# A change to a kernel

A Trainium2 kernel in Tile for eight cores. Each change is traced through the code before it is run; then its result is given, and at the end why.

## The inputs

From the reference program:

~~~python
kernel_name = 'mk_adj_resnorm_d2_adj_128_bdc0b7'
~~~

The reference program's inputs, by name, type and shape, before any split over the cores:

~~~text
x: bfloat16 [32, 512, 128]
adj: bfloat16 [512, 512]
L0_gnn_weight_1: bfloat16 [128, 128, 7]
L1_gnn_w3_w: bfloat16 [128, 256]
L1_gnn_w3_b: bfloat16 [128]
L1_gnn_u3_w: bfloat16 [128, 128]
L1_gnn_u3_b: bfloat16 [128]
L1_gnn_w4_w: bfloat16 [128, 256]
L1_gnn_w4_b: bfloat16 [128]
L1_gnn_w5_w: bfloat16 [128, 256]
L1_gnn_w5_b: bfloat16 [128]
L1_gnn_u5_w: bfloat16 [128, 128]
L1_gnn_u5_b: bfloat16 [128]
~~~

## The kernel

This version passes the check below.

~~~python
import concourse.bass as bass
import concourse.tile as tile
from concourse import mybir
from concourse.libnrt import PhysicalAddress, get_dma_mask_from_physical, logical_to_physical_core_id
from concourse.masks import make_identity
ACT = mybir.ActivationFunctionType
ALU = mybir.AluOpType
BF = mybir.dt.bfloat16
F32 = mybir.dt.float32
NB = 4
T = 4
FLIPS = 3
SKEW = 0.65
def input_shard_spec():
    return {"x": (("core_a", "core_b", "hbm"), None, None)}
class Plan:
    HOP = 0.17
    def __init__(self):
        self.ops = []
    def add(self, engine, dur, prio, deps, fn, lag=0.0):
        self.ops.append((engine, dur, prio, tuple(deps), fn, lag))
        return len(self.ops) - 1
    def source(self, at):
        self.ops.append((None, at, 0.0, (), None, 0.0))
        return len(self.ops) - 1
    def order(self):
        end = {i: op[1] for i, op in enumerate(self.ops) if op[0] is None}
        left = [i for i, op in enumerate(self.ops) if op[0] is not None]
        free, placed = {}, []
        while left:
            best = {}
            for i in left:
                engine, _, prio, deps, _, _ = self.ops[i]
                if all(d in end for d in deps):
                    start = max([free.get(engine, 0.0)] + [end[d] + self.HOP for d in deps])
                    best.setdefault(engine, []).append((start, prio, i))
            pick = None
            for engine, cands in best.items():
                first = min(c[0] for c in cands)
                c = min((c for c in cands if c[0] <= first + 0.02), key=lambda c: (c[1], c[2]))
                if pick is None or c[0] < pick[0]:
                    pick = c
            start, _, i = pick
            engine, dur = self.ops[i][:2]
            free[engine] = start + dur
            end[i] = start + dur + self.ops[i][5]
            placed.append((start, i))
            left.remove(i)
        placed.sort()
        return [self.ops[i][4] for _, i in placed]
def kernel(tc, ins, outs):
    nc = tc.nc
    x, adj, w = ins["x"], ins["adj"], ins["L0_gnn_weight_1"]
    out = outs[0]
    with (
        tc.sbuf_pool(name="const", bufs=1) as cp,
        tc.sbuf_pool(name="work", bufs=1) as wp,
        tc.psum_pool(name="ps", bufs=1) as pp,
    ):
        ones = cp.tile([128, 512], BF, name="ones")
        nc.vector.memset(ones[:], 1.0)
        ident = cp.tile([128, 128], BF, name="ident")
        make_identity(nc, ident[:])
        nident = cp.tile([128, 128], BF, name="nident")
        nc.vector.tensor_scalar(nident[:], ident[:], -1.0, None, ALU.mult)
        cmat = cp.tile([128, 128], BF, name="cmat")
        nc.vector.tensor_scalar(cmat[:], ident[:], 1.0 / 128, None, ALU.subtract)
        mhalf = cp.tile([128, T], F32, name="mhalf")
        nc.vector.memset(mhalf[:], -0.5)
        warm = cp.tile([1, 1], F32, name="warm")
        nc.scalar.activation(warm[:], ones[0:1, 0:1], ACT.Sigmoid)
        one = ones[0:1, 0:1]
        at = cp.tile([128, T, 512], BF, name="at")
        xt = cp.tile([128, NB, 512], BF, name="xt")
        w_sb = cp.tile([128, 128, 7], BF, name="w_sb")
        nc.scalar.dma_start(out=w_sb[:], in_=w[:, :, :])
        nc.sync.dma_start_transpose(out=xt[:, 0:1], in_=x[0])
        nc.sync.dma_start_transpose(out=at[:, :, 0:256], in_=adj[0:256, :])
        nc.sync.dma_start_transpose(out=at[:, :, 256:512], in_=adj[256:512, :])
        for b in range(1, NB):
            nc.sync.dma_start_transpose(out=xt[:, b : b + 1], in_=x[b])
        w3 = cp.tile([128, 256], BF, name="w3")
        w4 = cp.tile([128, 256], BF, name="w4")
        w5 = cp.tile([128, 256], BF, name="w5")
        u3 = cp.tile([128, 128], BF, name="u3")
        u5 = cp.tile([128, 128], BF, name="u5")
        for t_, nm in ((w4, "w4_w"), (u3, "u3_w"), (w3, "w3_w"), (w5, "w5_w"), (u5, "u5_w")):
            nc.sync.dma_start(out=t_[:], in_=ins["L1_gnn_" + nm][:, :])
        brow = cp.tile([1, 5, 128], BF, name="brow")
        for i, nm in enumerate(("w3_b", "w4_b", "w5_b", "u3_b", "u5_b")):
            nc.gpsimd.dma_start(out=brow[:, i], in_=ins["L1_gnn_" + nm][:].rearrange("(a c) -> a c", a=1))
        wu = pp.tile([128, 512], F32, name="wu", tag="A3", bufs=1)
        for i in range(9):
            nc.tensor.matmul(wu[:], lhsT=ones[:, 0:128], rhs=ones[:], start=True, stop=True)
        wm = cp.tile([128, 4, 128], F32, name="wm")
        wsum = cp.tile([128, 4], F32, name="wsum")
        wmean = cp.tile([128, 4], F32, name="wmean")
        wc = cp.tile([128, 4, 128], BF, name="wc")
        for k in (3, 2, 1, 0):
            nc.vector.scalar_tensor_tensor(
                wm[:, k], w_sb[:, :, k], 1.0, w_sb[:, :, k + 3] if k else ident[:], ALU.mult, ALU.add, accum_out=wsum[:, k : k + 1]
            )
            nc.vector.tensor_scalar(wmean[:, k : k + 1], wsum[:, k : k + 1], 1.0 / 128, None, ALU.mult)
            nc.vector.tensor_scalar(wc[:, k], wm[:, k], wmean[:, k : k + 1], None, ALU.subtract)
        wps = pp.tile([128, 4, 128], F32, name="wps", tag="B3", bufs=1)
        def wmm(o, terms):
            for i, (l, r) in enumerate(terms):
                nc.tensor.matmul(o, lhsT=l, rhs=r, start=(i == 0), stop=(i == len(terms) - 1))
        def halves(t_, i_):
            return [(t_[:, 0:128], i_[:]), (t_[:, 128:256], i_[:])]
        wmm(wps[:, 0], halves(w4, ident))
        wmm(wps[:, 1], halves(w3, ident) + halves(w4, nident))
        wmm(wps[:, 2], halves(w5, ident))
        wmm(wps[:, 3], [(u3[:], ident[:])])
        lw = cp.tile([128, 5, 128], BF, name="lw")
        nc.vector.tensor_copy(lw[:, 0:4], wps[:])
        ups = pp.tile([128, 136], F32, name="ups", tag="A3", bufs=1)
        wmm(ups[:, 0:128], [(u5[:], ident[:])])
        for i, (a, c) in enumerate(((1, 3), (0, 3), (2, 4))):
            wmm(ups[:, 128 + i : 129 + i], [(brow[:, a], one), (brow[:, c], one)])
        nc.vector.tensor_copy(lw[:, 4], ups[:, 0:128])
        bias = cp.tile([128, 3], F32, name="bias")
        nc.vector.tensor_copy(bias[:], ups[:, 128:131])
        W4, D34, W5, U3, U5 = (lw[:, i] for i in range(5))
        every = cp.tile([128, 8, NB, T * 128], BF, name="every")
        mine = [cp.tile([128, T, 128], BF, name=f"mine{b}") for b in range(NB)]
        ops = Plan()
        PE, AC, DV, PO = "PE", "ACT", "DVE", "POOL"
        st = [{} for _ in range(NB)]
        def bank(b, which, nm, dt=F32, shape=(128, T, 128)):
            return pp.tile(list(shape), dt, name=f"{nm}_{b}", tag=f"{which}{b}", bufs=1)
        def work(b, tag, nm, shape=(128, 512), dt=BF, bufs=2):
            return wp.tile(list(shape), dt, name=f"{nm}_{b}", tag=f"{tag}{b}", bufs=bufs)
        def rms(b, h, ps, dst, nm, prio, dep, on_act):
            s = st[b]
            def sq():
                ss = s["ss" + nm] = work(b, f"ss{h}", "ss" + nm, (128, 2), F32)
                src = ps()
                if not on_act:
                    y = s["y" + nm] = work(b, f"y{h}", "y" + nm, (128, 2, 128), F32)
                    nc.vector.tensor_copy(y[:], src[:])
                for t in range(2):
                    junk = work(b, f"junk{h}", f"junk{nm}_{t}", (128, 128), bufs=1)
                    if on_act:
                        nc.scalar.activation(junk[:], src[:, t], ACT.Square, scale=128.0**-0.5, accum_out=ss[:, t : t + 1])
                    else:
                        nc.vector.scalar_tensor_tensor(junk[:], y[:, t], 1.0 / 128, y[:, t], ALU.mult, ALU.mult, accum_out=ss[:, t : t + 1])
            def pw():
                rs = s["rs" + nm] = work(b, f"rs{h}", "rs" + nm, (128, 2), F32)
                ss = s["ss" + nm]
                nc.gpsimd.tensor_scalar(ss[:], ss[:], 1e-5, None, ALU.add)
                nc.gpsimd.tensor_tensor(rs[:], ss[:], mhalf[:, 0:2], ALU.pow)
            def scl():
                rs, src, d = s["rs" + nm], ps(), dst()
                for t in range(2):
                    if on_act:
                        nc.scalar.activation(d[:, t], src[:, t], ACT.Copy, scale=rs[:, t : t + 1])
                    else:
                        nc.vector.tensor_scalar(d[:, t], s["y" + nm][:, t], rs[:, t : t + 1], None, ALU.mult)
            e = AC if on_act else DV
            o1 = ops.add(e, 0.51 if on_act else 0.87, prio, [dep], sq)
            o2 = ops.add(PO, 0.8, prio, [o1], pw)
            return ops.add(e, 0.51 if on_act else 0.4, prio, [o2], scl)
        def graph(b):
            s = st[b]
            pos = [b * SKEW]
            def pe(dur, deps, fn):
                o = ops.add(PE, dur, pos[0], deps, fn)
                pos[0] += dur
                return o
            def on(e, dur, deps, fn):
                return ops.add(e, dur, pos[0], deps, fn)
            ev = {}
            halves_done = []
            for k in (3, 2, 1, 0):
                parts = [(("A", "B")[k % 2], 0, T)] if k else [("A", 0, 2), ("B", 2, 4)]
                done = []
                for which, lo, hi in parts:
                    key = f"s{k}{lo}"
                    def mmx(k=k, which=which, lo=lo, hi=hi, key=key):
                        ps = s[key] = bank(b, which, key, shape=(128, hi - lo, 128))
                        for t in range(lo, hi):
                            nc.tensor.matmul(ps[:, t - lo], lhsT=xt[:, b, t * 128 : (t + 1) * 128], rhs=wc[:, k], start=(t == lo), stop=(k == 3), skip_group_check=True)
                    def mma(k=k, lo=lo, hi=hi, key=key):
                        ps, prev = s[key], s["sn"]
                        for t in range(lo, hi):
                            for q in range(T):
                                nc.tensor.matmul(ps[:, t - lo], lhsT=at[:, q, t * 128 : (t + 1) * 128], rhs=prev[:, q], start=False, stop=(q == T - 1), skip_group_check=True)
                    war = [ev[j] for j in (2, 1) if j in ev and (("A", "B")[j % 2] == which)]
                    o = pe(0.066 * (hi - lo), [x_ready[b]] + war, mmx)
                    if k < 3:
                        o = pe(0.264 * (hi - lo), [o, ev[k + 1]], mma)
                    done.append(o)
                def evict(k=k):
                    sn = work(b, "sn", f"sn{k}", (128, T, 128))
                    (nc.scalar.copy if b % 2 else nc.vector.tensor_copy)(sn[:], s[f"s{k}0"][:])
                    s["sn"] = sn
                if k:
                    ev[k] = on(AC if b % 2 else DV, 0.48 if b % 2 else 0.6, done, evict)
                else:
                    halves_done = done
            hn0 = s["hn"] = work(b, "hn", "hn0", (128, T, 128))
            n0 = rms(b, 0, lambda: s["s00"], lambda: hn0[:, 0:2], "a0", pos[0], halves_done[0], True)
            n1 = rms(b, 1, lambda: s["s02"], lambda: hn0[:, 2:4], "a1", pos[0], halves_done[1], False)
            def flip(src, nm):
                ps = s["tp"] = bank(b, "B", "tp" + nm, BF)
                for t in range(T):
                    nc.tensor.transpose(ps[:, t], src[:, t], ident[:])
            f0 = pe(0.264, [n0, n1], lambda: flip(hn0, "x"))
            def ev0():
                hT = s["h"] = s["x2"] = cp.tile([128, 512], BF, name=f"x2t{b}")
                nc.vector.tensor_copy(hT[:], s["tp"][:].rearrange("p t c -> p (t c)"))
            h_ready = on(DV, 0.33, [f0], ev0)
            hn_ready = n1
            n_ready = [n0, n1]
            for step in range(5):
                nm = str(step)
                last = step == 4
                if last:
                    def qadd():
                        q = s["q"] = work(b, "q", "q", bufs=1)
                        nc.gpsimd.tensor_tensor(q[:], s["h"][:], s["x2"][:], ALU.add)
                    o_q = on(PO, 1.1, [h_ready], qadd)
                def mm_m(nm=nm):
                    ps = s["mp"] = bank(b, "A", "m" + nm, shape=(128, 512))
                    for q in range(T):
                        nc.tensor.matmul(ps[:], lhsT=s["hn"][:, q], rhs=at[:, q], start=(q == 0), stop=(q == T - 1))
                def ev_m(nm=nm):
                    m = s["m"] = work(b, "ms", "ms" + nm)
                    nc.scalar.copy(m[:], s["mp"][:])
                def mm_u(nm=nm):
                    ps = s["rz"] = bank(b, "B", "rz" + nm, shape=(128, 512))
                    nc.tensor.matmul(ps[:], lhsT=U3, rhs=s["h"][:], start=True, stop=False, skip_group_check=True)
                def mm_r():
                    nc.tensor.matmul(s["rz"][:], lhsT=W4, rhs=s["m"][:], start=False, stop=True, skip_group_check=True)
                def a_r(nm=nm):
                    r = s["r"] = work(b, "r", "r" + nm)
                    nc.scalar.activation(r[:], s["rz"][:], ACT.Sigmoid, bias=bias[:, 0:1])
                def mm_z():
                    nc.tensor.matmul(s["rz"][:], lhsT=D34, rhs=s["m"][:], start=False, stop=True, skip_group_check=True)
                def a_z(nm=nm):
                    z = s["z"] = work(b, "z", "z" + nm)
                    nc.scalar.activation(z[:], s["rz"][:], ACT.Sigmoid, bias=bias[:, 1:2])
                def v_rh(nm=nm):
                    rh = s["rh"] = work(b, "rh", "rh" + nm)
                    nc.vector.tensor_tensor(rh[:], s["r"][:], s["h"][:], ALU.mult)
                def mm_w5(nm=nm):
                    ps = s["hv"] = bank(b, "A", "hv" + nm, shape=(128, 512))
                    nc.tensor.matmul(ps[:], lhsT=W5, rhs=s["m"][:], start=True, stop=False)
                def mm_u5():
                    nc.tensor.matmul(s["hv"][:], lhsT=U5, rhs=s["rh"][:], start=False, stop=True)
                def a_g(nm=nm):
                    g = s["g"] = work(b, "g", "g" + nm)
                    nc.scalar.activation(g[:], s["hv"][:], ACT.Tanh, bias=bias[:, 2:3])
                o_m = pe(1.052, n_ready, mm_m)
                o_em = on(AC, 0.478, [o_m], ev_m)
                o_u = pe(0.263, [h_ready], mm_u)
                o_r = pe(0.263, [o_em, o_u], mm_r)
                o_ar = on(AC, 0.571, [o_r], a_r)
                o_w5 = pe(0.263, [o_em], mm_w5)
                o_z = pe(0.263, [o_ar], mm_z)
                o_rh = on(DV, 0.335, [o_ar], v_rh)
                o_u5 = pe(0.263, [o_w5, o_rh], mm_u5)
                o_g = on(AC, 0.571, [o_u5], a_g)
                o_az = on(AC, 0.571, [o_z], a_z)
                if step == FLIPS and b == NB - 1:
                    def mark():
                        nc.vector.tensor_copy(every[:, 0, :, 0:1], s["rh"][:, 0:NB].unsqueeze(2))
                    on(DV, 0.07, [o_rh], mark)
                if not last:
                    def v_d(nm=nm):
                        d = s["d"] = work(b, "d", "d" + nm)
                        nc.vector.tensor_tensor(d[:], s["g"][:], s["h"][:], ALU.subtract)
                    def v_e(nm=nm):
                        e = s["e"] = work(b, "e", "e" + nm)
                        nc.vector.tensor_tensor(e[:], s["d"][:], s["z"][:], ALU.mult)
                    def v_h(nm=nm):
                        h = work(b, "h", "h" + nm)
                        nc.vector.tensor_tensor(h[:], s["h"][:], s["e"][:], ALU.add)
                        s["h"] = h
                    def v_n(nm=nm):
                        h = s["hn"] = work(b, "hn", "hn" + nm, (128, T, 128))
                        nc.vector.tensor_copy(h[:], s["tp"][:])
                    o_d = on(DV, 0.335, [o_g], v_d)
                    o_e = on(DV, 0.335, [o_d, o_az], v_e)
                    h_ready = on(DV, 0.335, [o_e], v_h)
                    if step < FLIPS:
                        def d_n(nm=nm):
                            h = s["hn"] = work(b, "hn", "hn" + nm, (128, T, 128))
                            nc.sync.dma_start_transpose(out=h[:], in_=s["h"][:])
                        n_ready = [ops.add("SP", 0.5, pos[0], [h_ready], d_n, lag=1.9)]
                        continue
                    f = pe(0.264, [h_ready], lambda nm=nm: flip(s["h"][:].rearrange("p (t c) -> p t c", t=T), "h" + nm))
                    n_ready = [on(DV, 0.331, [f], v_n)]
                    continue
                def v_zh():
                    d = s["d"] = work(b, "d", "zh")
                    nc.vector.tensor_tensor(d[:], s["z"][:], s["h"][:], ALU.mult)
                def v_q2():
                    q = s["q2"] = work(b, "q2", "q2", bufs=1)
                    nc.vector.tensor_tensor(q[:], s["q"][:], s["d"][:], ALU.subtract)
                def v_zg():
                    e = s["e"] = work(b, "e", "zg")
                    nc.vector.tensor_tensor(e[:], s["z"][:], s["g"][:], ALU.mult)
                def v_f():
                    f = s["f"] = work(b, "f", "f", bufs=1)
                    nc.vector.tensor_tensor(f[:], s["q2"][:], s["e"][:], ALU.add)
                o_zh = on(DV, 0.335, [o_az], v_zh)
                o_q2 = on(DV, 0.335, [o_zh, o_q], v_q2)
                o_zg = on(DV, 0.335, [o_g, o_az], v_zg)
                o_f = on(DV, 0.335, [o_zg, o_q2], v_f)
                for h in range(2):
                    def fin(h=h):
                        ps = s[f"fp{h}"] = bank(b, "AB"[h], f"fp{h}", shape=(128, 2, 128))
                        for t in range(2):
                            nc.tensor.matmul(ps[:, t], lhsT=s["f"][:, 256 * h + t : 256 * h + 256 : 2], rhs=cmat[:], start=(t == 0), stop=True, skip_group_check=True)
                    o_fp = pe(0.132, [o_f], fin)
                    rms(b, h, lambda h=h: s[f"fp{h}"], lambda h=h: mine[b][:, 2 * h : 2 * h + 2], f"f{h}", pos[0], o_fp, h == 0)
        x_ready = [ops.source(13.2 + 0.3 * b) for b in range(NB)]
        for b in range(NB):
            graph(b)
        with tc.manual_schedule(engines={mybir.EngineType.PE, mybir.EngineType.Activation, mybir.EngineType.DVE}):
            for fn in ops.order():
                fn()
        o_view = out[:, :, :].rearrange("(r b) (h p t) c -> p r b h (t c)", b=NB, h=2, t=2)
        own = out[0:NB].rearrange("b (h p t) c -> p b h (t c)", h=2, t=2)
        for b in range(NB):
            with tc.collective(replica_groups=[list(range(8))], shared_outs=[every[:, :, b]], sems=1, stream=b) as cc:
                (recv,) = cc.sems
                for arm in tc.SwitchCoreId([mybir.EngineType.Pool, mybir.EngineType.SP], n=128):
                    rank = arm.logical % 8
                    root = PhysicalAddress.from_phys(logical_to_physical_core_id(arm.logical - rank, arm.node_id_4), arm.node_id_4)
                    if rank:
                        cc.remote_dma(every[:, rank, b], mine[b][:].rearrange("p t c -> p (t c)"), remote_sem=recv, pid=root.pnc, routing_id=root.rid,
                                      dma_engine_mask=get_dma_mask_from_physical(arm.pa.phys, root.phys))
                    else:
                        cc.wait_entry_barrier(synchronizes=[every[:, :, b]])
                        n = 0
                        for r in range(1, 8):
                            peer = PhysicalAddress.from_phys(logical_to_physical_core_id(arm.logical + r, arm.node_id_4), arm.node_id_4)
                            n += get_dma_mask_from_physical(peer.phys, arm.pa.phys).bit_count()
                        cc.wait_inc(recv, n, acquire=[every[:, :, b]])
                        nc.sync.dma_start(out=own[:, b], in_=mine[b][:].rearrange("p (h t) c -> p h (t c)", h=2))
                        for h in range(2):
                            nc.sync.dma_start(out=o_view[:, 1:8, b, h], in_=every[:, 1:8, b, 256 * h : 256 * h + 256])
~~~

## The check

Each version is built for the chip and then run in the instruction-level simulator with its race detector on. The run must end, and the outputs must be finite and agree with the reference within bounds. A version can fail by a data race, a semaphore race, a deadlock, NaN or inf, wrong values, a read of memory that it has not written, or a refusal by the build. The simulator fills memory that was never written with NaN and refuses most reads of bytes that still belong to an earlier tile. Tile gives a tile its slot at its first write; tiles of one tag take their slots in the order in which the code first writes them, while other ready work may be reordered; a deadlock over slots is found when the kernel is built.

## Change 1, to the kernel above

~~~diff
--- before.py
+++ after.py
@@ -10,44 +10,31 @@
 NB = 4
 T = 4
 FLIPS = 3
-SKEW = 0.65
+ORDER = """
+6 8 7 9 113 10* 111 11 112* 218 14 12 116 13* 114 16 15 115 17 18 119 216 21* 19 117 217* 22 321 20* 118* 323 221 219 322* 23 326 220 120 324 123 124
+222 325 125* 329 121 223* 224 26 226 225 27 227 228 31 231 24 229 327 25 232 230* 28 29 328 122 233 30 331 332 126 33 236 336* 127 34 237 234 337 128
+32 35 330 235* 131 37 36 338 333* 129 132 241 238 130* 38 239 334 136 39 240 133 134 40 43 243 135 242 335 244 246 137 138 339 245 341 141 247 340*
+139 248 41 342* 140 249 142 343 250 42 253 143 344 346 144 345 44 46 145 45 148 348 347 349 48 351 47 49 350 251 51 352 50 353 146 354 252 52 355 358
+53 147 254 256 54 255 149 151 55 150 58 258 257 259 153 261 152 154 260 356 155 262 156 56 263 157 357 264 158 361 265 57 359 159 268 360 59 163 160
+60 61 363 362 364 63 366 62 64 365 266 65 367 66 368 161 267* 369 269 67 162 271 370 373 68 270 164 166 69 165 272 273 70 73 276 274 168 167 275 169
+171 371 277 170 278 279 71 372* 280 172 374 173 72 376 283 174 375 76 74 175 178 378 75 377 379 381 281 78 380 79 282 382 77 176 80 383 384 81 82 284
+385 177 286 83 388 285 84 179 181 87 180 90 288 85 289 183 86* 287 182 290 184 88 185 292 291 187 386 89 293 186 294 93 91 387 297 188 300 92 295 189
+389 296 391 192 390 94 95 190 98 96 393 298 97 397 99 191* 100 394 101 392 395 299* 193 396 102 398 301 194 107 399 103 303 108* 302 195 196 104 198
+305 304 109 197 400 306 308 401 200 406 403 402 307 199 201 309 404 110* 311 105 310 203 312 202 405* 313 317 314 106 409 407 318 204 315 206 408 205
+319 207 410 316* 411 208 414 212 209* 412 320* 413 415 210 416 213 417 214 418 211 423 419 424 215 420 425 421 426* 422*
+"""
 def input_shard_spec():
     return {"x": (("core_a", "core_b", "hbm"), None, None)}
 class Plan:
-    HOP = 0.17
     def __init__(self):
         self.ops = []
-    def add(self, engine, dur, prio, deps, fn, lag=0.0):
-        self.ops.append((engine, dur, prio, tuple(deps), fn, lag))
+    def add(self, engine, dur, deps, fn, lag=0.0, alt=None):
+        self.ops.append((engine, dur, tuple(deps), fn, lag, alt))
         return len(self.ops) - 1
-    def source(self, at):
-        self.ops.append((None, at, 0.0, (), None, 0.0))
-        return len(self.ops) - 1
-    def order(self):
-        end = {i: op[1] for i, op in enumerate(self.ops) if op[0] is None}
-        left = [i for i, op in enumerate(self.ops) if op[0] is not None]
-        free, placed = {}, []
-        while left:
-            best = {}
-            for i in left:
-                engine, _, prio, deps, _, _ = self.ops[i]
-                if all(d in end for d in deps):
-                    start = max([free.get(engine, 0.0)] + [end[d] + self.HOP for d in deps])
-                    best.setdefault(engine, []).append((start, prio, i))
-            pick = None
-            for engine, cands in best.items():
-                first = min(c[0] for c in cands)
-                c = min((c for c in cands if c[0] <= first + 0.02), key=lambda c: (c[1], c[2]))
-                if pick is None or c[0] < pick[0]:
-                    pick = c
-            start, _, i = pick
-            engine, dur = self.ops[i][:2]
-            free[engine] = start + dur
-            end[i] = start + dur + self.ops[i][5]
-            placed.append((start, i))
-            left.remove(i)
-        placed.sort()
-        return [self.ops[i][4] for _, i in placed]
+    def emit(self):
+        for word in ORDER.split():
+            op = self.ops[int(word.rstrip("*"))]
+            op[3](op[5][0] if word.endswith("*") else op[0])
 def kernel(tc, ins, outs):
     nc = tc.nc
     x, adj, w = ins["x"], ins["adj"], ins["L0_gnn_weight_1"]
@@ -61,15 +48,12 @@
         nc.vector.memset(ones[:], 1.0)
         ident = cp.tile([128, 128], BF, name="ident")
         make_identity(nc, ident[:])
-        nident = cp.tile([128, 128], BF, name="nident")
-        nc.vector.tensor_scalar(nident[:], ident[:], -1.0, None, ALU.mult)
         cmat = cp.tile([128, 128], BF, name="cmat")
         nc.vector.tensor_scalar(cmat[:], ident[:], 1.0 / 128, None, ALU.subtract)
         mhalf = cp.tile([128, T], F32, name="mhalf")
         nc.vector.memset(mhalf[:], -0.5)
         warm = cp.tile([1, 1], F32, name="warm")
         nc.scalar.activation(warm[:], ones[0:1, 0:1], ACT.Sigmoid)
-        one = ones[0:1, 0:1]
         at = cp.tile([128, T, 512], BF, name="at")
         xt = cp.tile([128, NB, 512], BF, name="xt")
         w_sb = cp.tile([128, 128, 7], BF, name="w_sb")
@@ -79,16 +63,16 @@
         nc.sync.dma_start_transpose(out=at[:, :, 256:512], in_=adj[256:512, :])
         for b in range(1, NB):
             nc.sync.dma_start_transpose(out=xt[:, b : b + 1], in_=x[b])
-        w3 = cp.tile([128, 256], BF, name="w3")
-        w4 = cp.tile([128, 256], BF, name="w4")
-        w5 = cp.tile([128, 256], BF, name="w5")
-        u3 = cp.tile([128, 128], BF, name="u3")
-        u5 = cp.tile([128, 128], BF, name="u5")
-        for t_, nm in ((w4, "w4_w"), (u3, "u3_w"), (w3, "w3_w"), (w5, "w5_w"), (u5, "u5_w")):
-            nc.sync.dma_start(out=t_[:], in_=ins["L1_gnn_" + nm][:, :])
-        brow = cp.tile([1, 5, 128], BF, name="brow")
-        for i, nm in enumerate(("w3_b", "w4_b", "w5_b", "u3_b", "u5_b")):
-            nc.gpsimd.dma_start(out=brow[:, i], in_=ins["L1_gnn_" + nm][:].rearrange("(a c) -> a c", a=1))
+        wraw = cp.tile([128, 3, 2, 128], BF, name="wraw")
+        wnat = cp.tile([128, 5, 128], BF, name="wnat")
+        for i, nm in ((1, "w4_w"), (0, "w3_w"), (2, "w5_w")):
+            nc.sync.dma_start(out=wraw[:, i].rearrange("p a c -> p (a c)"), in_=ins["L1_gnn_" + nm][:, :])
+        nc.sync.dma_start(out=wnat[:, 3], in_=ins["L1_gnn_u3_w"][:, :])
+        nc.sync.dma_start(out=wnat[:, 4], in_=ins["L1_gnn_u5_w"][:, :])
+        bnat = cp.tile([16, 128], BF, name="bnat")
+        nc.gpsimd.memset(bnat[:], 0.0)
+        for i, nm in enumerate(("w4_b", "w3_b", "w5_b", "u3_b", "u5_b")):
+            nc.gpsimd.dma_start(out=bnat[i : i + 1], in_=ins["L1_gnn_" + nm][:].rearrange("(a c) -> a c", a=1))
         wu = pp.tile([128, 512], F32, name="wu", tag="A3", bufs=1)
         for i in range(9):
             nc.tensor.matmul(wu[:], lhsT=ones[:, 0:128], rhs=ones[:], start=True, stop=True)
@@ -102,226 +86,213 @@
             )
             nc.vector.tensor_scalar(wmean[:, k : k + 1], wsum[:, k : k + 1], 1.0 / 128, None, ALU.mult)
             nc.vector.tensor_scalar(wc[:, k], wm[:, k], wmean[:, k : k + 1], None, ALU.subtract)
-        wps = pp.tile([128, 4, 128], F32, name="wps", tag="B3", bufs=1)
-        def wmm(o, terms):
-            for i, (l, r) in enumerate(terms):
-                nc.tensor.matmul(o, lhsT=l, rhs=r, start=(i == 0), stop=(i == len(terms) - 1))
-        def halves(t_, i_):
-            return [(t_[:, 0:128], i_[:]), (t_[:, 128:256], i_[:])]
-        wmm(wps[:, 0], halves(w4, ident))
-        wmm(wps[:, 1], halves(w3, ident) + halves(w4, nident))
-        wmm(wps[:, 2], halves(w5, ident))
-        wmm(wps[:, 3], [(u3[:], ident[:])])
+        wsum32 = cp.tile([128, 2, 128], F32, name="wsum32")
+        nc.gpsimd.tensor_tensor(wsum32[:], wraw[:, 0:2, 0], wraw[:, 0:2, 1], ALU.add)
+        nc.gpsimd.tensor_copy(wnat[:, 0], wsum32[:, 1])
+        nc.gpsimd.tensor_tensor(wnat[:, 1], wsum32[:, 0], wsum32[:, 1], ALU.subtract)
+        nc.gpsimd.tensor_tensor(wnat[:, 2], wraw[:, 2, 0], wraw[:, 2, 1], ALU.add)
         lw = cp.tile([128, 5, 128], BF, name="lw")
-        nc.vector.tensor_copy(lw[:, 0:4], wps[:])
-        ups = pp.tile([128, 136], F32, name="ups", tag="A3", bufs=1)
-        wmm(ups[:, 0:128], [(u5[:], ident[:])])
-        for i, (a, c) in enumerate(((1, 3), (0, 3), (2, 4))):
-            wmm(ups[:, 128 + i : 129 + i], [(brow[:, a], one), (brow[:, c], one)])
-        nc.vector.tensor_copy(lw[:, 4], ups[:, 0:128])
+        nc.sync.dma_start_transpose(out=lw[:], in_=wnat[:].rearrange("p k c -> p (k c)"))
+        bT = cp.tile([128, 1, 16], BF, name="bT")
+        nc.sync.dma_start_transpose(out=bT[:], in_=bnat[:])
         bias = cp.tile([128, 3], F32, name="bias")
-        nc.vector.tensor_copy(bias[:], ups[:, 128:131])
+        nc.gpsimd.tensor_tensor(bias[:, 0:1], bT[:, 0, 0:1], bT[:, 0, 3:4], ALU.add)
+        nc.gpsimd.tensor_tensor(bias[:, 1:2], bT[:, 0, 1:2], bT[:, 0, 3:4], ALU.add)
+        nc.gpsimd.tensor_tensor(bias[:, 2:3], bT[:, 0, 2:3], bT[:, 0, 4:5], ALU.add)
         W4, D34, W5, U3, U5 = (lw[:, i] for i in range(5))
         every = cp.tile([128, 8, NB, T * 128], BF, name="every")
         mine = [cp.tile([128, T, 128], BF, name=f"mine{b}") for b in range(NB)]
         ops = Plan()
-        PE, AC, DV, PO = "PE", "ACT", "DVE", "POOL"
+        PE, AC, DV, PO, SP = "PE", "ACT", "DVE", "POOL", "SP"
         st = [{} for _ in range(NB)]
+        V, S = nc.vector, nc.scalar
+        def copy(e, dst, src):
+            (S.copy if e == AC else V.tensor_copy)(dst, src)
         def bank(b, which, nm, dt=F32, shape=(128, T, 128)):
             return pp.tile(list(shape), dt, name=f"{nm}_{b}", tag=f"{which}{b}", bufs=1)
         def work(b, tag, nm, shape=(128, 512), dt=BF, bufs=2):
             return wp.tile(list(shape), dt, name=f"{nm}_{b}", tag=f"{tag}{b}", bufs=bufs)
-        def rms(b, h, ps, dst, nm, prio, dep, on_act):
+        def rms(b, h, ps, dst, nm, dep):
             s = st[b]
-            def sq():
+            def sq(e):
                 ss = s["ss" + nm] = work(b, f"ss{h}", "ss" + nm, (128, 2), F32)
-                src = ps()
-                if not on_act:
-                    y = s["y" + nm] = work(b, f"y{h}", "y" + nm, (128, 2, 128), F32)
-                    nc.vector.tensor_copy(y[:], src[:])
+                src = s["src" + nm] = ps()
+                if e == DV:
+                    src = s["src" + nm] = work(b, f"y{h}", "y" + nm, (128, 2, 128), F32)
+                    V.tensor_copy(src[:], ps()[:])
                 for t in range(2):
                     junk = work(b, f"junk{h}", f"junk{nm}_{t}", (128, 128), bufs=1)
-                    if on_act:
-                        nc.scalar.activation(junk[:], src[:, t], ACT.Square, scale=128.0**-0.5, accum_out=ss[:, t : t + 1])
+                    if e == AC:
+                        S.activation(junk[:], src[:, t], ACT.Square, scale=128.0**-0.5, accum_out=ss[:, t : t + 1])
                     else:
-                        nc.vector.scalar_tensor_tensor(junk[:], y[:, t], 1.0 / 128, y[:, t], ALU.mult, ALU.mult, accum_out=ss[:, t : t + 1])
-            def pw():
+                        V.scalar_tensor_tensor(junk[:], src[:, t], 1.0 / 128, src[:, t], ALU.mult, ALU.mult, accum_out=ss[:, t : t + 1])
+            def pw(e):
                 rs = s["rs" + nm] = work(b, f"rs{h}", "rs" + nm, (128, 2), F32)
                 ss = s["ss" + nm]
                 nc.gpsimd.tensor_scalar(ss[:], ss[:], 1e-5, None, ALU.add)
                 nc.gpsimd.tensor_tensor(rs[:], ss[:], mhalf[:, 0:2], ALU.pow)
-            def scl():
-                rs, src, d = s["rs" + nm], ps(), dst()
+            def scl(e):
+                rs, src, d = s["rs" + nm], s["src" + nm], dst()
                 for t in range(2):
-                    if on_act:
-                        nc.scalar.activation(d[:, t], src[:, t], ACT.Copy, scale=rs[:, t : t + 1])
+                    if e == AC:
+                        S.activation(d[:, t], src[:, t], ACT.Copy, scale=rs[:, t : t + 1])
                     else:
-                        nc.vector.tensor_scalar(d[:, t], s["y" + nm][:, t], rs[:, t : t + 1], None, ALU.mult)
-            e = AC if on_act else DV
-            o1 = ops.add(e, 0.51 if on_act else 0.87, prio, [dep], sq)
-            o2 = ops.add(PO, 0.8, prio, [o1], pw)
-            return ops.add(e, 0.51 if on_act else 0.4, prio, [o2], scl)
+                        V.tensor_scalar(d[:, t], src[:, t], rs[:, t : t + 1], None, ALU.mult)
+            o1 = ops.add(AC, 0.53, [dep], sq, alt=(DV, 0.9))
+            o2 = ops.add(PO, 0.95, [o1], pw)
+            return ops.add(DV, 0.5, [o2], scl, alt=(AC, 0.5))
         def graph(b):
             s = st[b]
-            pos = [b * SKEW]
-            def pe(dur, deps, fn):
-                o = ops.add(PE, dur, pos[0], deps, fn)
-                pos[0] += dur
-                return o
-            def on(e, dur, deps, fn):
-                return ops.add(e, dur, pos[0], deps, fn)
-            ev = {}
-            halves_done = []
+            ev, tail = {}, []
             for k in (3, 2, 1, 0):
-                parts = [(("A", "B")[k % 2], 0, T)] if k else [("A", 0, 2), ("B", 2, 4)]
-                done = []
-                for which, lo, hi in parts:
+                for which, lo, hi in [(("A", "B")[k % 2], 0, T)] if k else [("A", 0, 2), ("B", 2, 4)]:
                     key = f"s{k}{lo}"
-                    def mmx(k=k, which=which, lo=lo, hi=hi, key=key):
+                    def mmx(e, k=k, which=which, lo=lo, hi=hi, key=key):
                         ps = s[key] = bank(b, which, key, shape=(128, hi - lo, 128))
                         for t in range(lo, hi):
                             nc.tensor.matmul(ps[:, t - lo], lhsT=xt[:, b, t * 128 : (t + 1) * 128], rhs=wc[:, k], start=(t == lo), stop=(k == 3), skip_group_check=True)
-                    def mma(k=k, lo=lo, hi=hi, key=key):
+                    def mma(e, k=k, lo=lo, hi=hi, key=key):
                         ps, prev = s[key], s["sn"]
                         for t in range(lo, hi):
                             for q in range(T):
                                 nc.tensor.matmul(ps[:, t - lo], lhsT=at[:, q, t * 128 : (t + 1) * 128], rhs=prev[:, q], start=False, stop=(q == T - 1), skip_group_check=True)
-                    war = [ev[j] for j in (2, 1) if j in ev and (("A", "B")[j % 2] == which)]
-                    o = pe(0.066 * (hi - lo), [x_ready[b]] + war, mmx)
+                    war = [ev[j] for j in (3, 2, 1) if j in ev and (("A", "B")[j % 2] == which)]
+                    o = ops.add(PE, 0.066 * (hi - lo), [x_ready[b]] + war, mmx)
                     if k < 3:
-                        o = pe(0.264 * (hi - lo), [o, ev[k + 1]], mma)
-                    done.append(o)
-                def evict(k=k):
+                        o = ops.add(PE, 0.264 * (hi - lo), [o, ev[k + 1], a_ready], mma)
+                    if not k:
+                        tail.append(o)
+                def evict(e, k=k):
                     sn = work(b, "sn", f"sn{k}", (128, T, 128))
-                    (nc.scalar.copy if b % 2 else nc.vector.tensor_copy)(sn[:], s[f"s{k}0"][:])
+                    copy(e, sn[:], s[f"s{k}0"][:])
                     s["sn"] = sn
                 if k:
-                    ev[k] = on(AC if b % 2 else DV, 0.48 if b % 2 else 0.6, done, evict)
-                else:
-                    halves_done = done
+                    ev[k] = ops.add(AC, 0.478, [o], evict, alt=(DV, 0.598))
             hn0 = s["hn"] = work(b, "hn", "hn0", (128, T, 128))
-            n0 = rms(b, 0, lambda: s["s00"], lambda: hn0[:, 0:2], "a0", pos[0], halves_done[0], True)
-            n1 = rms(b, 1, lambda: s["s02"], lambda: hn0[:, 2:4], "a1", pos[0], halves_done[1], False)
-            def flip(src, nm):
-                ps = s["tp"] = bank(b, "B", "tp" + nm, BF)
+            n_ready = [
+                rms(b, 0, lambda: s["s00"], lambda: hn0[:, 0:2], "a0", tail[0]),
+                rms(b, 1, lambda: s["s02"], lambda: hn0[:, 2:4], "a1", tail[1]),
+            ]
+            def flip(src, nm, which):
+                ps = s["tp"] = bank(b, which, "tp" + nm, BF)
                 for t in range(T):
                     nc.tensor.transpose(ps[:, t], src[:, t], ident[:])
-            f0 = pe(0.264, [n0, n1], lambda: flip(hn0, "x"))
-            def ev0():
+            o = ops.add(PE, 0.264, n_ready, lambda e: flip(hn0, "x", "B"))
+            def ev0(e):
                 hT = s["h"] = s["x2"] = cp.tile([128, 512], BF, name=f"x2t{b}")
-                nc.vector.tensor_copy(hT[:], s["tp"][:].rearrange("p t c -> p (t c)"))
-            h_ready = on(DV, 0.33, [f0], ev0)
-            hn_ready = n1
-            n_ready = [n0, n1]
+                copy(e, hT[:], s["tp"][:].rearrange("p t c -> p (t c)"))
+            h_ready = ops.add(DV, 0.331, [o], ev0, alt=(AC, 0.478))
             for step in range(5):
                 nm = str(step)
                 last = step == 4
-                if last:
-                    def qadd():
-                        q = s["q"] = work(b, "q", "q", bufs=1)
-                        nc.gpsimd.tensor_tensor(q[:], s["h"][:], s["x2"][:], ALU.add)
-                    o_q = on(PO, 1.1, [h_ready], qadd)
-                def mm_m(nm=nm):
+                def qadd(e):
+                    q = s["q"] = work(b, "q", "q", bufs=1)
+                    nc.gpsimd.tensor_tensor(q[:], s["h"][:], s["x2"][:], ALU.add)
+                def mm_m(e, nm=nm):
                     ps = s["mp"] = bank(b, "A", "m" + nm, shape=(128, 512))
                     for q in range(T):
                         nc.tensor.matmul(ps[:], lhsT=s["hn"][:, q], rhs=at[:, q], start=(q == 0), stop=(q == T - 1))
-                def ev_m(nm=nm):
+                def ev_m(e, nm=nm):
                     m = s["m"] = work(b, "ms", "ms" + nm)
-                    nc.scalar.copy(m[:], s["mp"][:])
-                def mm_u(nm=nm):
+                    copy(e, m[:], s["mp"][:])
+                def mm_u(e, nm=nm):
                     ps = s["rz"] = bank(b, "B", "rz" + nm, shape=(128, 512))
                     nc.tensor.matmul(ps[:], lhsT=U3, rhs=s["h"][:], start=True, stop=False, skip_group_check=True)
-                def mm_r():
+                def mm_r(e):
                     nc.tensor.matmul(s["rz"][:], lhsT=W4, rhs=s["m"][:], start=False, stop=True, skip_group_check=True)
-                def a_r(nm=nm):
+                def a_r(e, nm=nm):
                     r = s["r"] = work(b, "r", "r" + nm)
-                    nc.scalar.activation(r[:], s["rz"][:], ACT.Sigmoid, bias=bias[:, 0:1])
-                def mm_z():
+                    S.activation(r[:], s["rz"][:], ACT.Sigmoid, bias=bias[:, 0:1])
+                def mm_z(e):
                     nc.tensor.matmul(s["rz"][:], lhsT=D34, rhs=s["m"][:], start=False, stop=True, skip_group_check=True)
-                def a_z(nm=nm):
+                def a_z(e, nm=nm):
                     z = s["z"] = work(b, "z", "z" + nm)
-                    nc.scalar.activation(z[:], s["rz"][:], ACT.Sigmoid, bias=bias[:, 1:2])
-                def v_rh(nm=nm):
+                    S.activation(z[:], s["rz"][:], ACT.Sigmoid, bias=bias[:, 1:2])
+                def v_rh(e, nm=nm):
                     rh = s["rh"] = work(b, "rh", "rh" + nm)
-                    nc.vector.tensor_tensor(rh[:], s["r"][:], s["h"][:], ALU.mult)
-                def mm_w5(nm=nm):
+                    V.tensor_tensor(rh[:], s["r"][:], s["h"][:], ALU.mult)
+                def mm_w5(e, nm=nm):
                     ps = s["hv"] = bank(b, "A", "hv" + nm, shape=(128, 512))
                     nc.tensor.matmul(ps[:], lhsT=W5, rhs=s["m"][:], start=True, stop=False)
-                def mm_u5():
+                def mm_u5(e):
                     nc.tensor.matmul(s["hv"][:], lhsT=U5, rhs=s["rh"][:], start=False, stop=True)
-                def a_g(nm=nm):
+                def a_g(e, nm=nm):
                     g = s["g"] = work(b, "g", "g" + nm)
-                    nc.scalar.activation(g[:], s["hv"][:], ACT.Tanh, bias=bias[:, 2:3])
-                o_m = pe(1.052, n_ready, mm_m)
-                o_em = on(AC, 0.478, [o_m], ev_m)
-                o_u = pe(0.263, [h_ready], mm_u)
-                o_r = pe(0.263, [o_em, o_u], mm_r)
-                o_ar = on(AC, 0.571, [o_r], a_r)
-                o_w5 = pe(0.263, [o_em], mm_w5)
-                o_z = pe(0.263, [o_ar], mm_z)
-                o_rh = on(DV, 0.335, [o_ar], v_rh)
-                o_u5 = pe(0.263, [o_w5, o_rh], mm_u5)
-                o_g = on(AC, 0.571, [o_u5], a_g)
-                o_az = on(AC, 0.571, [o_z], a_z)
+                    S.activation(g[:], s["hv"][:], ACT.Tanh, bias=bias[:, 2:3])
+                if last:
+                    o_q = ops.add(PO, 1.1, [h_ready], qadd)
+                o_m = ops.add(PE, 1.052, n_ready, mm_m)
+                o_em = ops.add(AC, 0.478, [o_m], ev_m, alt=(DV, 0.598))
+                o_u = ops.add(PE, 0.263, [h_ready, w_ready], mm_u)
+                o_r = ops.add(PE, 0.263, [o_em, o_u], mm_r)
+                o_ar = ops.add(AC, 0.571, [o_r], a_r)
+                o_w5 = ops.add(PE, 0.263, [o_em], mm_w5)
+                o_z = ops.add(PE, 0.263, [o_ar], mm_z)
+                o_rh = ops.add(DV, 0.335, [o_ar], v_rh)
+                o_u5 = ops.add(PE, 0.263, [o_w5, o_rh], mm_u5)
+                o_g = ops.add(AC, 0.571, [o_u5], a_g)
+                o_az = ops.add(AC, 0.571, [o_z], a_z)
                 if step == FLIPS and b == NB - 1:
-                    def mark():
-                        nc.vector.tensor_copy(every[:, 0, :, 0:1], s["rh"][:, 0:NB].unsqueeze(2))
-                    on(DV, 0.07, [o_rh], mark)
+                    def mark(e):
+                        V.tensor_copy(every[:, 0, :, 0:1], s["rh"][:, 0:NB].unsqueeze(2))
+                    ops.add(DV, 0.07, [o_rh], mark)
                 if not last:
-                    def v_d(nm=nm):
+                    def v_d(e, nm=nm):
                         d = s["d"] = work(b, "d", "d" + nm)
-                        nc.vector.tensor_tensor(d[:], s["g"][:], s["h"][:], ALU.subtract)
-                    def v_e(nm=nm):
-                        e = s["e"] = work(b, "e", "e" + nm)
-                        nc.vector.tensor_tensor(e[:], s["d"][:], s["z"][:], ALU.mult)
-                    def v_h(nm=nm):
+                        V.tensor_tensor(d[:], s["g"][:], s["h"][:], ALU.subtract)
+                    def v_e(e, nm=nm):
+                        t = s["e"] = work(b, "e", "e" + nm)
+                        V.tensor_tensor(t[:], s["d"][:], s["z"][:], ALU.mult)
+                    def v_h(e, nm=nm):
                         h = work(b, "h", "h" + nm)
-                        nc.vector.tensor_tensor(h[:], s["h"][:], s["e"][:], ALU.add)
+                        V.tensor_tensor(h[:], s["h"][:], s["e"][:], ALU.add)
                         s["h"] = h
-                    def v_n(nm=nm):
-                        h = s["hn"] = work(b, "hn", "hn" + nm, (128, T, 128))
-                        nc.vector.tensor_copy(h[:], s["tp"][:])
-                    o_d = on(DV, 0.335, [o_g], v_d)
-                    o_e = on(DV, 0.335, [o_d, o_az], v_e)
-                    h_ready = on(DV, 0.335, [o_e], v_h)
+                    o_d = ops.add(DV, 0.335, [o_g], v_d)
+                    o_e = ops.add(DV, 0.335, [o_d, o_az], v_e)
+                    h_ready = ops.add(DV, 0.335, [o_e], v_h)
                     if step < FLIPS:
-                        def d_n(nm=nm):
+                        def d_n(e, nm=nm):
                             h = s["hn"] = work(b, "hn", "hn" + nm, (128, T, 128))
                             nc.sync.dma_start_transpose(out=h[:], in_=s["h"][:])
-                        n_ready = [ops.add("SP", 0.5, pos[0], [h_ready], d_n, lag=1.9)]
+                        n_ready = [ops.add(SP, 1.154, [h_ready], d_n, lag=1.35)]
                         continue
-                    f = pe(0.264, [h_ready], lambda nm=nm: flip(s["h"][:].rearrange("p (t c) -> p t c", t=T), "h" + nm))
-                    n_ready = [on(DV, 0.331, [f], v_n)]
+                    def v_n(e, nm=nm):
+                        h = s["hn"] = work(b, "hn", "hn" + nm, (128, T, 128))
+                        copy(e, h[:], s["tp"][:])
+                    o = ops.add(PE, 0.264, [h_ready], lambda e, nm=nm: flip(s["h"][:].rearrange("p (t c) -> p t c", t=T), "h" + nm, "A"))
+                    n_ready = [ops.add(DV, 0.331, [o], v_n, alt=(AC, 0.478))]
                     continue
-                def v_zh():
+                def v_zh(e):
                     d = s["d"] = work(b, "d", "zh")
-                    nc.vector.tensor_tensor(d[:], s["z"][:], s["h"][:], ALU.mult)
-                def v_q2():
+                    V.tensor_tensor(d[:], s["z"][:], s["h"][:], ALU.mult)
+                def v_q2(e):
                     q = s["q2"] = work(b, "q2", "q2", bufs=1)
-                    nc.vector.tensor_tensor(q[:], s["q"][:], s["d"][:], ALU.subtract)
-                def v_zg():
-                    e = s["e"] = work(b, "e", "zg")
-                    nc.vector.tensor_tensor(e[:], s["z"][:], s["g"][:], ALU.mult)
-                def v_f():
+                    V.tensor_tensor(q[:], s["q"][:], s["d"][:], ALU.subtract)
+                def v_zg(e):
+                    t = s["e"] = work(b, "e", "zg")
+                    V.tensor_tensor(t[:], s["z"][:], s["g"][:], ALU.mult)
+                def v_f(e):
                     f = s["f"] = work(b, "f", "f", bufs=1)
-                    nc.vector.tensor_tensor(f[:], s["q2"][:], s["e"][:], ALU.add)
-                o_zh = on(DV, 0.335, [o_az], v_zh)
-                o_q2 = on(DV, 0.335, [o_zh, o_q], v_q2)
-                o_zg = on(DV, 0.335, [o_g, o_az], v_zg)
-                o_f = on(DV, 0.335, [o_zg, o_q2], v_f)
+                    V.tensor_tensor(f[:], s["q2"][:], s["e"][:], ALU.add)
+                o_zh = ops.add(DV, 0.335, [o_az], v_zh)
+                o_q2 = ops.add(DV, 0.335, [o_zh, o_q], v_q2)
+                o_zg = ops.add(DV, 0.335, [o_g, o_az], v_zg)
+                o_f = ops.add(DV, 0.335, [o_zg, o_q2], v_f)
                 for h in range(2):
-                    def fin(h=h):
+                    def fin(e, h=h):
                         ps = s[f"fp{h}"] = bank(b, "AB"[h], f"fp{h}", shape=(128, 2, 128))
                         for t in range(2):
                             nc.tensor.matmul(ps[:, t], lhsT=s["f"][:, 256 * h + t : 256 * h + 256 : 2], rhs=cmat[:], start=(t == 0), stop=True, skip_group_check=True)
-                    o_fp = pe(0.132, [o_f], fin)
-                    rms(b, h, lambda h=h: s[f"fp{h}"], lambda h=h: mine[b][:, 2 * h : 2 * h + 2], f"f{h}", pos[0], o_fp, h == 0)
-        x_ready = [ops.source(13.2 + 0.3 * b) for b in range(NB)]
+                    o_fp = ops.add(PE, 0.132, [o_f], fin)
+                    finals.append(rms(b, h, lambda h=h: s[f"fp{h}"], lambda h=h: mine[b][:, 2 * h : 2 * h + 2], f"f{h}", o_fp))
+        finals = []
+        x_ready = [ops.add(None, t, (), None) for t in (13.1, 14.7, 15.85, 17.0)]
+        a_ready = ops.add(None, 14.0, (), None)
+        w_ready = ops.add(None, 25.0, (), None)
         for b in range(NB):
             graph(b)
-        with tc.manual_schedule(engines={mybir.EngineType.PE, mybir.EngineType.Activation, mybir.EngineType.DVE}):
-            for fn in ops.order():
-                fn()
+        with tc.manual_schedule(engines={mybir.EngineType.PE, mybir.EngineType.Activation, mybir.EngineType.DVE, mybir.EngineType.Pool}):
+            ops.emit()
         o_view = out[:, :, :].rearrange("(r b) (h p t) c -> p r b h (t c)", b=NB, h=2, t=2)
         own = out[0:NB].rearrange("b (h p t) c -> p b h (t c)", h=2, t=2)
         for b in range(NB):
~~~

### Trace

1. Inventory, in diff order.
- The `Plan` scheduler is replaced by a fixed `ORDER` string; `*` selects `op[5][0]`, the alternative engine. Durations and sources become data only.
- `nident` and `one` go.
- `w3/w4/w5/u3/u5/brow` become `wraw` [128,3,2,128], `wnat` [128,5,128] and `bnat` [16,128].
- The PE weight transposes in `wps` (tag B3) and `ups` (tag A3) go. Pool sums, two SP transposes (`lw`, `bT`) and Pool bias adds replace them.
- `rms`, `evict`, `ev0`, `ev_m` and `v_n` can run on ACT or DVE; a `y0` tag appears.
- The step-3 flip moves from bank B to bank A.
- Pool joins the manual schedule.

2. Do the numbers in `ORDER` match the ops? Sources are 0–3 (`x_ready`), 4 (`a_ready`) and 5 (`w_ready`). A graph has 12 ops up to the k=0 `mma`s, 6 for two `rms`, 2 for flip and `ev0`, 15 each for steps 0–2, 16 for step 3, 12 for step 4, 4 for zh to f, and 8 at the end: 12+6+2+45+16+12+4+8 = 105. The graphs are 6–110, 111–215, 216–320, and 321–426 with `mark` as 397. The largest word is 426, which fits.

3. Do starred ops all have an `alt`? 10, 13, 112, 118, 217, 223, 322, 325 are evicts; 130, 235, 340 are `ev0`; 267, 299, 342, 372, 405 are `ev_m`; 86, 191 are `v_n`; 21, 108, 209, 333, 336 are `sq`; 20, 110, 125, 230, 316, 320, 422, 426 are `scl`. All were added with `alt=`, so `op[5][0]` is never an index into None.

4. Is the string a valid order at the start, where closures read `s["sn"]` at emission? Graph 0: 6, 8, 7, 9, 10*, 11, 14, 12, 13*, 16, 15, 17. Op 9 follows 7 (sn3); 12 follows 10 and precedes 13, so it reads sn2; 15 and 17 follow 13 and read sn1. Op 14 takes bank A0 after 10 has read s20; 16 takes B0 after 13. Graph 1 begins 113, 111, 112*, 116, 114, 115, 119, 117, 118*; k=2 opening before k=3 is harmless because the banks differ. Graph 3 emits 332 before 330, both after 328. No slot is requested before the last reader of its predecessor is emitted.

5. Middle trip, graph 0: 18, 21*, 19, 22, 20*, 23, then 26, 27, 31, 24, 25, 28, 29, 30, 33, 34, 32, 35, 37, 36, 38, 39, 40. Op 26 puts m0 in A0 after 18 and 20* read s00. Op 31 takes A0 after 27. Op 24 puts tp in B0 after 21* copied s02 to `y`; 23 reads `y`. Op 28 takes B0 after 25. Op 32 adds into rz only after 30 read it. Op 43 (next `mm_u`) follows 36, so `s["rz"]` is not replaced early, and it follows 39, so `s["h"]` is h0.

6. Step 3 and the flip in bank A. Graph 2: 283, 281, 282, 284, 286, 285, 288, 289, 287, 290, 292, 291, 293, 294, 297, 300, 295, 296, 298. `hv` is read by 290 before 295 takes A2; 296 reads tp before 298 takes A2; 300 takes B2 after 291. Could the transpose upset accumulation bits? `mm_m` opens with `start=(q == 0)`, clearing them, and `mm_u` has its own bank. Graphs 0 (90, 85, 86*, 88), 1 (190, 191*, 193) and 3 (401, 402, 404) have the same shape.

7. Last trip, graph 3: 406, 403, 402, 404, 405*, 409, 407, 408, 410, 411, 414, 412, 413, 415, 416, 417, 418, 423, 419, 424, 420, 425, 421, 426*, 422*. Op 423 takes B3 after 414 read rz; 419 takes A3 after 413. `mark` (397) follows 393 and precedes 411, so it reads rh of step 3. Graph 1 emits 206 before 205, but `v_zg` writes `s["e"]` and `v_q2` reads `s["d"]`; 207 follows both.

8. Engine swaps in `rms`. With `sq` on ACT, `src` is the PSUM tile and the default `scl` on DVE reads it: one PSUM tensor input plus an SBUF pointer scalar, legal. With `sq` on DVE, `src` is `y` in SBUF, which either engine may read. Could ACT and DVE read one bank together? `scl` needs `rs`, which needs `pw`, which needs `ss` from both squares, so the reads are separated. Both SBUF inputs of `scalar_tensor_tensor` start at partition 0.

9. Weights. `wraw[:, 0]` is w3, 1 is w4, 2 is w5. `wsum32[:, 1]` is the sum of w4's halves, giving `wnat[:, 0]`; `wnat[:, 1]` is w3 minus w4; `wnat[:, 2]` is w5; 3 and 4 are u3, u5. By the convention of `at`, the transpose gives `lw[p,k,r] = wnat[r, k*128+p]`, each block transposed. The old `matmul(lhsT=w, rhs=ident)` gave the same transpose, in the same order. The difference is still taken in fp32 before rounding.

10. Biases. `bnat` rows are w4, w3, w5, u3, u5; row sums (0,3), (1,3), (2,4) equal the old pairs w4+u3, w3+u3, w5+u5. Rows 5–15 are zeroed by the memset, so the transpose reads no unwritten bytes; the memset and row DMAs share the tile and are ordered by its dependencies. Is a [16,128] transpose allowed? The Trainium skill's DMA page asks for 2-byte data, a partition count that is a multiple of 16, an SBUF destination and 32-byte alignment; it names fewer than 16 rows or 128 columns as the sub-tile case. This is one tile exactly. Both transposes are issued from SP like the others, so no second transposing stream appears.

11. Pool's compute operands are all SBUF, among them `wraw`, `wsum32`, `wnat`, `bT`, `bias`, `ss`, `q`. Pool's emitted order is part of the topological order checked above, so a fixed Pool queue adds no cycle. New space is under 4 KiB for weights and 8 KiB for `y0`, with removals beside it; the total stays near 170 KiB of about 208.

12. Remaining names: `finals`, `a_ready` and `w_ready` are bound before `graph(b)` is called; `SP` is defined. Each closure takes `e`, and `v_e` and `v_zg` rename their tile `t`. The collective tail is unchanged, and `mine` is written by both `scl` halves.

13. Weighing: no ordering, slot or value fault emerges. The riskiest new access is the `bT` transpose of `bnat`, closed by `nc.gpsimd.memset(bnat[:], 0.0)` and the exact 16×128 tile. The residual risk is a builder rule not visible here, or a slip in the long order. The forecast is a pass.

Verdict before the run: it passes the check (chance of passing: 86 in 100).

### Result

The version passed the check.

## Why change 1 passed

A near version deadlocked:

~~~text
concourse.bass_interp.DeadlockException: Deadlock detected!
Tile tph3_2_1125 (needed by I-1126, InstMatmult from kernel.py::179) is waiting for a slot of tag 'B2' of pool 'ps' (bufs=1); all of that tag's slots are held by rz4_2_1116.
If the tiles on a line above must be live at the same time, raise bufs= for their tag or give some of them another tag.
Core 0, ins I-1127, InstMatmult from kernel.py::179 deadlocked waiting for instruction I-1126, InstMatmult from kernel.py::179 to start in instruction I-1127
Core 0, ins I-1128, InstMatmult from kernel.py::179 deadlocked waiting for instruction I-1126, InstMatmult from kernel.py::179 to start in instruction I-1128
[cut]
~~~

From that version to this one:

~~~diff
--- before.py
+++ after.py
@@ -12,15 +12,15 @@
 FLIPS = 3
 ORDER = """
-6 8 7 9 113 10* 111 11 112* 218 14 12 114 13* 116 115 15 16 17 18 117 21* 19 119 216 118 22 323 217* 321 20* 121 122 322 23 219 126* 326 220 26 127
-120 128 27 324 123 124 31 325* 24 221 25* 222 125 28 223 129 29 130 327 30 33 226 227 328 34 231 133 224 225 35 232 131 228 37 233 229 32 329 132* 330
-36 331 230* 332 38 333 134 39 236 336* 135 40 334 138 234 237 43 337 235 136 139 335 241 140 238 338 239 137 142 240 341 141 243 339 143 342 244 340
-242 245 41 144 246 145 247 343 248 42 344 346 249 345 148 44 250 253 348 45 347 46 351 349 48 47 146 350 51 352 49 353 147 251 354 50 355 358 52 252
-149 151 53 150 254 54 256 255 153 152 55 58 156 154 258 257 155 356 261 157 259 158 357* 260 56 159 262 160 359 263 57 361 163 264 360 59 61 265 60
-268 363 362 364 63 366 62 64 365 161 65 367 66 266 368 67 162 369 68 164 370 267 166 69 373 165 269 73 70 270 168 167 271 171 169 273 272 170 274 371
-275 172 276 173 71 277 372 174 278 175 374 279 72 376 178 375 283 280 74 76 378 75 377 379 381 78 77 176 380 81 382 79 177 383 281 80 384 385 179 82
-282 181 388 83 180 286 84 284 183 182 87 285 85 184 186 86 90 287 288 185 88 291 187 289 188 386 89* 290 189 91 292 192 93 387* 92 190 195 293 389 95
-94 390 191 391 96 294 98 193 393 297 97 397 99 300 100 194 394 101 295 395 392 102 196 296 396 198 103 398 107 298 197 399 108 400 200 199 104 403 406
-299* 201 203 401 301 202 109 402 303 204 404 302 206 105 205 110* 305 304 207 405 306 106 212 308 208 409 213* 407 209 408 309 210 307 310 410 411 214
-414 311 412 312 211* 415 313 215* 317 416 314 318* 413 315 417 319 418 316 419 423 420 320 424 421 425 422* 426
+6 8 7 9 113 10* 111 11 112* 218 14 12 116 13* 114 16 15 115 17 18 119 216 21* 19 117 217* 22 321 20* 118* 323 221 219 322* 23 326 220 120 324 123 124
+222 325 125* 329 121 223* 224 26 226 225 27 227 228 31 231 24 229 327 25 232 230* 28 29 328 122 233 30 331 332 126 33 236 336* 127 34 237 234 337 128
+32 35 330 235* 131 37 36 338 333* 129 132 241 238 130* 38 239 334 136 39 240 133 134 40 43 243 135 242 335 244 246 137 138 339 245 341 141 247 340*
+139 248 41 342* 140 249 142 343 250 42 253 143 344 346 144 345 44 46 145 45 148 348 347 349 48 351 47 49 350 251 51 352 50 353 146 354 252 52 355 358
+53 147 254 256 54 255 149 151 55 150 58 258 257 259 153 261 152 154 260 356 155 262 156 56 263 157 357 264 158 361 265 57 359 159 268 360 59 163 160
+60 61 363 362 364 63 366 62 64 365 266 65 367 66 368 161 267* 369 269 67 162 271 370 373 68 270 164 166 69 165 272 273 70 73 276 274 168 167 275 169
+171 371 277 170 278 279 71 372* 280 172 374 173 72 376 283 174 375 76 74 175 178 378 75 377 379 381 281 78 380 79 282 382 77 176 80 383 384 81 82 284
+385 177 286 83 388 285 84 179 181 87 180 90 288 85 289 183 86* 287 182 290 184 88 185 292 291 187 386 89 293 186 294 93 91 387 297 188 300 92 295 189
+389 296 391 192 390 94 95 190 98 96 393 298 97 397 99 191* 100 394 101 392 395 299* 193 396 102 398 301 194 107 399 103 303 108* 302 195 196 104 198
+305 304 109 197 400 306 308 401 200 406 403 402 307 199 201 309 404 110* 311 105 310 203 312 202 405* 313 317 314 106 409 407 318 204 315 206 408 205
+319 207 410 316* 411 208 414 212 209* 412 320* 413 415 210 416 213 417 214 418 211 423 419 424 215 420 425 421 426* 422*
 """
 def input_shard_spec():
@@ -174,9 +174,9 @@
                 rms(b, 1, lambda: s["s02"], lambda: hn0[:, 2:4], "a1", tail[1]),
             ]
-            def flip(src, nm):
-                ps = s["tp"] = bank(b, "B", "tp" + nm, BF)
+            def flip(src, nm, which):
+                ps = s["tp"] = bank(b, which, "tp" + nm, BF)
                 for t in range(T):
                     nc.tensor.transpose(ps[:, t], src[:, t], ident[:])
-            o = ops.add(PE, 0.264, n_ready, lambda e: flip(hn0, "x"))
+            o = ops.add(PE, 0.264, n_ready, lambda e: flip(hn0, "x", "B"))
             def ev0(e):
                 hT = s["h"] = s["x2"] = cp.tile([128, 512], BF, name=f"x2t{b}")
@@ -260,5 +260,5 @@
                         h = s["hn"] = work(b, "hn", "hn" + nm, (128, T, 128))
                         copy(e, h[:], s["tp"][:])
-                    o = ops.add(PE, 0.264, [h_ready], lambda e, nm=nm: flip(s["h"][:].rearrange("p (t c) -> p t c", t=T), "h" + nm))
+                    o = ops.add(PE, 0.264, [h_ready], lambda e, nm=nm: flip(s["h"][:].rearrange("p (t c) -> p t c", t=T), "h" + nm, "A"))
                     n_ready = [ops.add(DV, 0.331, [o], v_n, alt=(AC, 0.478))]
                     continue
~~~

The place most easily broken is the step-3 flip. For b=2 `ORDER` emits 300 (`mm_u` of step 4, tile `rz4_2`) before 295 (the flip); for b=0 it emits 90 before 85. `mm_u` takes bank B through `bank(b, "B", "rz" + nm, ...)`. The step-4 `mm_r` cannot finish that tile until `ev_m`, which follows `mm_m`, which reads the `hn` that `v_n` copies from the flip.

The near version also has 300 before 295, but its flip asks for `bank(b, "B", "tp" + nm, BF)`. With `bufs=1` the flip waits for `rz4_2` to leave, and `rz4_2` waits for the flip. The message names exactly this: `tph3_2_1125` waits for tag 'B2', held by `rz4_2_1116`.

The line that prevents it here passes "A" to `flip`. Bank A2 was last held by `hv`, read by 290 before 295; 296 then reads `tp` before 298 takes A2. Bank B2 is free for 300 because 291 has read the step-3 `rz`.

The deciding rule comes from the message and the stated slot behaviour: first writes of one tag follow code order. Since the cycle is found at build, the near version gives no program. This version on a chip: not run.

The trace in hindsight. The forecast was right. Step 6 decided it: it follows 290, 300, 295, 296, 298 through banks A2 and B2, though it does not say that bank B would have closed a cycle there. Its "the same shape" also leaves unsaid that only graphs 0 and 2 put `mm_u` before the flip.

Step 3 is false in "217, 223, 322, 325 are evicts" of the starred list: 325 carries no star, so 30 starred words remain, all with an `alt`. Step 11 is false in "under 4 KiB for weights": `wraw` 1536, `wnat` 1280, `bnat` 256, `wsum32` 1024 and `bT` 32 make 4128 bytes. Its "8 KiB for `y0`" is false too: of the h=0 `sq` ops only 209 and 333 are starred onto DVE, so only b=1 and b=3 make a `y0` tag, two 1 KiB buffers each, 4 KiB in all. None of these slips moves the outcome. The pass settles, for the check only, step 10's 16×128 transpose and the long order doubted in step 13.

To carry over. When a fixed emission order lets an accumulator's opening matmul precede work that its later matmuls depend on, check that none of that work needs a slot of the same single-buffer PSUM tag.
